# A change to a kernel

A Trainium2 kernel in Tile for eight cores. Each change is traced through the code before it is run; then its result is given, and at the end why.

## The inputs

From the reference program:

~~~python
kernel_name = 'mk_seq_postln_d1_jaxref_r8_d7400a'
~~~

The reference program's inputs, by name, type and shape, before any split over the cores:

~~~text
L0_attn_x: bfloat16 [4, 512, 128]
L0_attn_qkv_w: bfloat16 [384, 128]
L0_attn_qkv_b: bfloat16 [384]
L0_attn_fc_w: bfloat16 [128, 128]
L0_attn_fc_b: bfloat16 [128]
L0_ffn_w1_w: bfloat16 [512, 128]
L0_ffn_w1_s: bfloat16 [512]
L0_ffn_w2_w: bfloat16 [512, 128]
L0_ffn_w2_s: bfloat16 [512]
L0_ffn_h1_w: bfloat16 [512, 512]
L0_ffn_h1_s: bfloat16 [512]
L0_ffn_h2_w: bfloat16 [512, 512]
L0_ffn_h2_s: bfloat16 [512]
L0_ffn_w3_w: bfloat16 [128, 512]
L0_ffn_w3_s: bfloat16 [128]
~~~

## The kernel

This version passes the check below.

~~~python
import contextlib
import math
import concourse.bass as bass
import concourse.tile as tile
from concourse import mybir
from concourse.libnrt import ArmIdentity
from concourse.kernels.custom_comms.operand import get_peer_info
AF = mybir.ActivationFunctionType
OP = mybir.AluOpType
AX = mybir.AxisListType
ENG = mybir.EngineType
F32 = mybir.dt.float32
BF = mybir.dt.bfloat16
SCALE = 8 ** -0.5
EPS = 1e-5
SHIFT = 70.0 / SCALE
ARMS = 128
GROW = 1.0234375
L_MIN = 1e-34
def input_shard_spec():
    batch = ("core_a", "core_b")
    spec = {"L0_attn_x": (batch, None, None)}
    for n in ("w1", "w2"):
        spec[f"L0_ffn_{n}_w"] = (batch, None)
        spec[f"L0_ffn_{n}_s"] = (batch,)
    for n in ("h1", "h2"):
        spec[f"L0_ffn_{n}_w"] = (batch, "hbm")
        spec[f"L0_ffn_{n}_s"] = (batch,)
    return spec
def _rank_addr(arm, r):
    want = arm.logical - arm.logical % 8 + r
    for k in range(ARMS):
        a = ArmIdentity(k, n=ARMS)
        if a.logical == want and a.pa.rid == arm.pa.rid:
            return a.pa
    raise ValueError(want)
def kernel(tc, ins, outs):
    nc = tc.nc
    out = outs[0]
    with tc.sbuf_pool(name="cst", bufs=1) as cst, tc.sbuf_pool(name="wrk", bufs=2) as wrk, \
            tc.sbuf_pool(name="pp", bufs=1) as pp, \
            tc.psum_pool(name="ps", bufs=2) as ps:
        order = {ENG.PE, ENG.Activation, ENG.DVE, ENG.Pool, ENG.SP}
        k = _Kernel(tc, nc, ins, cst, wrk, ps, pp)
        with contextlib.ExitStack() as spool:
            k.pss = spool.enter_context(tc.psum_pool(name="pss", bufs=2))
            with tc.manual_schedule(engines=order):
                k.start()
                k.front()
            with tc.manual_schedule(engines={ENG.Activation}):
                k.attend()
                spool.close()
                k.clear()
                with tc.collective(replica_groups=[list(range(8))], shared_outs=[k.every[:]], sems=1) as cc, \
                        tc.psum_pool(name="pst", bufs=4, reuse_waits="tile") as k.pst:
                    k.cc = cc
                    k.tail()
        o2 = out[:, :, :].rearrange("b (r p t) e -> p (b r) t e", r=2, p=128)
        nc.sync.dma_start(out=o2[:, 0], in_=k.mine[:])
        nc.sync.dma_start(out=o2[:, 1:8], in_=k.every[:, 1:8])
class _Kernel:
    def __init__(self, tc, nc, ins, cst, wrk, ps, pp):
        self.tc, self.nc, self.ins, self.cst, self.wrk, self.ps, self.pp = tc, nc, ins, cst, wrk, ps, pp
    def c(self, shape, name, dt=BF):
        return self.cst.tile(shape, dt, name=name)
    def ld(self, eng, shape, name, src):
        t = self.c(shape, name)
        eng.dma_start(out=t[:], in_=src)
        return t
    def start(self):
        nc, ins, g, v = self.nc, self.ins, self.nc.gpsimd, self.nc.vector
        self.hb = nc.tensor.partition_id() % 2
        x = ins["L0_attn_x"]
        self.xk = self.ld(nc.sync, [128, 2, 2, 128], "xk", x[0, :, :].rearrange("(h p t) d -> p h t d", h=2, p=128))
        self.wn = self.ld(nc.scalar, [96, 4, 128], "wn", ins["L0_attn_qkv_w"][:, :].rearrange("(c p) d -> p c d", p=96))
        nc.scalar.preload_act_table_set("natural_log_exp_and_others")
        col = lambda n: ins[n].rearrange("(p o) -> p o", p=128)
        self.brow0 = self.ld(nc.sync, [1, 384], "brow0", ins["L0_attn_qkv_b"].rearrange("(o e) -> o e", o=1))
        self.raw = self.c([128, 768], "raw")
        self.sraw = self.c([128, 4], "sraw")
        o = 0
        for i, n in enumerate(("w1", "w2", "h1", "h2")):
            w = ins[f"L0_ffn_{n}_w"]
            nc.sync.dma_start(out=self.raw[:, o:o + w.shape[1]], in_=w[:, :])
            o += w.shape[1]
        for i, n in enumerate(("w1", "w2", "h1", "h2")):
            nc.sync.dma_start(out=self.sraw[:, i:i + 1], in_=col(f"L0_ffn_{n}_s"))
        self.s3 = self.ld(nc.sync, [128, 1], "s3", col("L0_ffn_w3_s"))
        self.n3 = self.ld(nc.sync, [128, 512], "n3", ins["L0_ffn_w3_w"][:, :])
        self.vb = self.c([128, 1], "vb")
        nc.sync.dma_start(out=self.vb[:], in_=ins["L0_attn_qkv_b"].rearrange("(h s j) -> h j s", s=3, j=8)[:, :, 2])
        self.fcw = self.ld(nc.sync, [128, 128], "fcw", ins["L0_attn_fc_w"][:, :])
        self.fcb = self.ld(nc.sync, [128, 1], "fcb", col("L0_attn_fc_b"))
        self.zz = self.c([128, 512], "zz")
        v.memset(self.zz[:], 0.0)
        self.wTp = self.c([128, 2, 8, 32], "wTp")
        v.memset(self.wTp[:], 0.0)
        self.bpad = self.c([1, 8, 32], "bpad")
        v.memset(self.bpad[:], 0.0)
        v.memset(self.bpad[:, :, 16:18], -SHIFT)
        self.one1 = self.c([1, 128], "one1")
        v.memset(self.one1[:], 1.0)
        self.every = self.c([128, 8, 2, 128], "every")
        self.mine = self.c([128, 2, 128], "mine")
        self.x1T = self.c([128, 256], "x1T")
        self.r2 = [self.c([128, 2, 256], f"r2{i}") for i in range(2)]
        self.pt3 = [self.c([128, 1024], f"p{i}") for i in range(3)]
        self.ident = ident = self.c([128, 128], "ident")
        g.memset(ident[:], 0.0)
        hm = self.hm = self.c([128, 4, 2], "hm", F32)
        g.memset(hm[:], 1.0)
        spr = self.c([128, 4, 2], "spr", F32)
        g.memset(spr[:], 0.0)
        self.selN = self.c([128, 4, 32], "selN")
        g.memset(self.selN[:], 0.0)
        g.affine_select(out=ident[:], in_=ident[:], compare_op=OP.not_equal, fill=1.0, base=0,
                        pattern=[[-1, 128]], channel_multiplier=1)
        g.affine_select(out=hm[:], in_=hm[:], compare_op=OP.is_ge, fill=0.0, base=0,
                        pattern=[[-32, 4], [-8, 2]], channel_multiplier=1)
        g.affine_select(out=hm[:], in_=hm[:], compare_op=OP.is_ge, fill=0.0, base=7,
                        pattern=[[32, 4], [8, 2]], channel_multiplier=-1)
        g.affine_select(out=spr[:], in_=spr[:], compare_op=OP.not_equal, fill=1.0, base=-16,
                        pattern=[[-32, 4], [-1, 2]], channel_multiplier=1)
        g.tensor_scalar(self.selN[:, :, 16:18], hm[:], GROW, None, op0=OP.mult)
        self.tiny = self.c([128, 1], "tiny", F32)
        g.memset(self.tiny[:], 1e-30)
        self.eps = self.c([128, 1], "eps", F32)
        g.memset(self.eps[:], EPS)
        self.onesc = self.c([128, 1], "onesc")
        g.memset(self.onesc[:], 1.0)
        self.lm = self.c([128, 3], "lm", F32)
        self.lrow = self.c([1, 16, 9], "lrow")
        g.memset(self.lrow[:], 0.0)
        g.memset(self.lrow[:, :, 8:9], 1e-37)
        self.nhalf = self.c([128, 1], "nhalf", F32)
        g.memset(self.nhalf[:], -0.5)
        self.vaug = self.c([128, 4, 16, 9], "vaug")
        g.memset(self.vaug[:, :, :, 8:9], 1.0)
        hs = self.c([128, 8], "hs")
        g.tensor_tensor(hs[:], hm[:].rearrange("p g j -> p (g j)"), spr[:].rearrange("p g j -> p (g j)"), op=OP.add)
        self.mk = self.c([128, 8, 128], "mk")
        g.tensor_copy(self.mk[:], hs[:].unsqueeze(2).to_broadcast([128, 8, 128]))
        self.kneg = self.c([128, 1], "kneg", F32)
        v.tensor_reduce(out=self.kneg[:], in_=spr[:].rearrange("p g j -> p (g j)"), axis=AX.X, op=OP.add, negate=True)
    def dummy(self, k, n=256):
        for _ in range(k):
            self.nc.tensor.matmul(self.dm[:, 0:n], lhsT=self.zz[:, 0:128], rhs=self.zz[:, 0:n], start=True, stop=True)
    def front(self):
        nc, ps, wrk, v, a, pe = self.nc, self.ps, self.wrk, self.nc.vector, self.nc.scalar, self.nc.tensor
        ident, wTp, vaug = self.ident, self.wTp, self.vaug
        self.dmk = None
        self.sp, self.pt, self.o, self.ab, self.on, self.y, self.oT, self.x1 = {}, {}, {}, {}, {}, {}, {}, {}
        self.dm = ps.tile([128, 512], F32, name="dm", tag="o")
        pe.matmul(self.dm[:, 0:256], lhsT=self.zz[:, 0:128], rhs=self.zz[:, bass.ds(self.hb * 256, 256)], start=True, stop=True)
        self.dummy(3)
        xp = ps.tile([128, 512], BF, name="xp", tag="m")
        for i in range(4):
            pe.transpose(xp[:, i * 128:(i + 1) * 128], self.xk[:, i // 2, i % 2, :], ident[:])
        self.xT = xT = self.c([128, 576], "xT")
        v.memset(xT[:, 512:576], 0.0)
        v.tensor_copy(xT[:, 0:512], xp[:])
        a.copy(self.bpad[:, :, 0:16].rearrange("o h (a j) -> o h a j", a=2),
               self.brow0[:].rearrange("o (h a s j) -> o s h a j", a=2, s=3, j=8)[:, 0])
        wp = [ps.tile([128, 192], BF, name="wp0", tag="m"), self.pss.tile([128, 192], BF, name="wp1", tag="s")]
        for i in range(4):
            pe.transpose(wp[i // 2][:, 96 * (i % 2):96 * (i % 2) + 96], self.wn[:, i, :], ident[0:96, 0:96])
        qp0 = ps.tile([128, 258], F32, name="qp0", tag="o")
        for i in range(2):
            pe.matmul(qp0[:, 256 + i:257 + i], lhsT=self.bpad[:, 4 * i:4 * i + 4].rearrange("o g r -> o (g r)"),
                      rhs=self.one1[:, 0:1], start=True, stop=True)
        wpv = [w[:].rearrange("d (h a s j) -> d s h a j", a=2, s=3, j=8) for w in wp]
        wto = lambda q, i: wTp[:, q, 4 * i:4 * i + 4, 0:16].rearrange("d h (a j) -> d h a j", a=2)
        v.tensor_copy(wto(1, 0), wpv[0][:, 1])
        a.copy(wto(0, 0), wpv[0][:, 0])
        v.tensor_copy(wto(1, 1), wpv[1][:, 1])
        v.tensor_copy(wto(0, 1), wpv[1][:, 0])
        bcol = self.bcol = self.c([128, 2], "bcol", F32)
        v.tensor_copy(bcol[:], qp0[:, 256:258])
        wTv = self.c([128, 128], "wTv")
        for i in range(2):
            a.copy(wTv[:, 64 * i:64 * i + 64].rearrange("d (h j) -> d h j", j=8),
                   wp[i][:].rearrange("d (h s j) -> d s h j", s=3, j=8)[:, 2])
        kT = self.kT = [self.c([128, 512], f"kT{i}") for i in range(2)]
        qm = self.qm = [[self.c([128, 2, 4, 128], f"qm{i}{t}") for t in range(2)] for i in range(2)]
        selN = self.selN[:].rearrange("p g r -> p (g r)")
        def projk(i, dst):
            pe.matmul(dst, lhsT=wTp[:, 1, 4 * i:4 * i + 4].rearrange("d g r -> d (g r)"), rhs=xT[:, 0:512], start=True, stop=True)
        def projq(i, dst):
            pe.matmul(dst, lhsT=wTp[:, 0, 4 * i:4 * i + 4].rearrange("d g r -> d (g r)"),
                      rhs=xT[:, bass.ds(self.hb * 256, 256)], start=True, stop=True)
        def qfin(i, t, src, ct):
            xq = wrk.tile([128, 128], BF, name=f"xq{i}{t}", tag="xq")
            if i == 0:
                v.scalar_tensor_tensor(out=xq[:], in0=src, scalar=bcol[:, 0:1], in1=ct, op0=OP.add, op1=OP.add)
            else:
                v.tensor_tensor(xq[:], src, ct, op=OP.add)
            for hq in range(2):
                v.tensor_tensor(qm[i][t][:, hq], xq[:].unsqueeze(1).to_broadcast([128, 4, 128]),
                                self.mk[:, 4 * hq:4 * hq + 4], op=OP.mult)
        qsq = [self.c([128, 256], f"qsq{i}") for i in range(2)]
        ksq = [self.c([128, 512], f"ksq{i}") for i in range(2)]
        k2 = [self.c([128, 1], f"k2{i}", F32) for i in range(2)]
        kp = self.pss.tile([128, 2, 512], F32, name="kp", tag="s")
        projk(0, kp[:, 0])
        projq(0, qp0[:, 0:256])
        vp = self.pss.tile([128, 2, 512], F32, name="vp", tag="s")
        projk(1, vp[:, 1])
        kn = ps.tile([128, 512], F32, name="kn0", tag="m")
        for w in (slice(0, 256), slice(256, 512)):
            a.activation(ksq[0][:, w], kp[:, 0, w], AF.Square)
            pe.matmul(kn[:, w], lhsT=selN, rhs=ksq[0][:, w], start=True, stop=True)
        a.activation(qsq[0][:], qp0[:, 0:256], AF.Square, bias=bcol[:, 0:1])
        a.activation(kT[0][:], kp[:, 0], AF.Identity, bias=self.kneg[:])
        qn0 = ps.tile([128, 256], F32, name="qn0", tag="m")
        pe.matmul(qn0[:], lhsT=selN, rhs=qsq[0][:], start=True, stop=True)
        v.tensor_reduce(out=k2[0][:], in_=kn[:], axis=AX.X, op=OP.max)
        v.tensor_scalar(kT[1][:], vp[:, 1], self.kneg[:], None, op0=OP.add)
        qp1 = ps.tile([128, 256], F32, name="qp1", tag="m")
        projq(1, qp1[:])
        self.dummy(2)
        for kt in range(4):
            pe.matmul(vp[:, 0, kt * 128:(kt + 1) * 128], lhsT=xT[:, kt * 128:(kt + 1) * 128], rhs=wTv[:], start=True, stop=True)
        lq = [self.c([128, 128], f"lq{t}", F32) for t in range(2)]
        ct = [self.c([128, 128], f"ct{t}") for t in range(2)]
        for t in range(2):
            a.activation(lq[t][:], qn0[:, 128 * t:128 * t + 128], AF.Ln, bias=self.tiny[:], scale=k2[0][:])
            a.activation(ct[t][:], lq[t][:], AF.Exp, scale=0.5)
        a.copy(vaug[:, :, :, 0:8], vp[:, 0].rearrange("p (k h j) -> p k h j", k=4, j=8))
        a.activation(ksq[1][:], kT[1][:], AF.Square)
        self.consts2()
        self.dummy(2)
        self.wprep()
        qfin(0, 0, qp0[:, 0:128], ct[0][:])
        self.S(0)
        self.S(1)
        self.oinit(0)
        self.wevac()
        qs1 = self.c([128, 256], "qs1", F32)
        v.tensor_scalar(qs1[:], qp1[:], bcol[:, 1:2], None, op0=OP.add)
        v.tensor_tensor(qsq[1][:], qs1[:], qs1[:], op=OP.mult)
        kn1 = ps.tile([128, 512], F32, name="kn1", tag="m")
        pe.matmul(kn1[:], lhsT=selN, rhs=ksq[1][:], start=True, stop=True)
        qn1 = ps.tile([128, 256], F32, name="qn1", tag="m")
        pe.matmul(qn1[:], lhsT=selN, rhs=qsq[1][:], start=True, stop=True)
        v.tensor_reduce(out=k2[1][:], in_=kn1[:], axis=AX.X, op=OP.max)
        qk1 = self.c([128, 256], "qk1", F32)
        v.tensor_scalar(qk1[:], qn1[:], k2[1][:], 1e-30, op0=OP.mult, op1=OP.add)
        qfin(0, 1, qp0[:, 128:256], ct[1][:])
        self.share()
        self.attend = lambda: self._attend(locals_)
        locals_ = dict(qfin=qfin, qk1=qk1, qs1=qs1)
    def _attend(self, d):
        ps, v, a, pe = self.ps, self.nc.vector, self.nc.scalar, self.nc.tensor
        qfin, qk1, qs1 = (d[n] for n in "qfin qk1 qs1".split())
        ct1 = self.c([128, 256], "ct1")
        def guard_s1():
            a.activation(qk1[:], qk1[:], AF.Ln)
            a.activation(ct1[:], qk1[:], AF.Exp, scale=0.5)
        def qfin1(t):
            return lambda: qfin(1, t, qs1[:, 128 * t:128 * t + 128], ct1[:, 128 * t:128 * t + 128])
        acts = {2: guard_s1}
        fill = {
            2: [qfin1(0)], 3: [self.fcprep], 4: [qfin1(1)], 5: [self.bprep], 6: [self.w3prep],
            8: [lambda: self.ypre(0)], 9: [lambda: self.norm(0), lambda: self.low(0)],
            10: [lambda: self.onT(0)], 11: [lambda: self.fc(0), lambda: self.ln1(0), lambda: self.norm(1), lambda: self.low(1)],
            12: [lambda: self.onT(1)], 13: [lambda: self.ypre(1), lambda: self.fc(1), lambda: self.ln1(1)],
            14: [lambda: self.x1t(0), lambda: self.keep(1)],
        }
        with self.tc.manual_schedule(engines={ENG.PE, ENG.Activation}):
            for n in range(16):
                self.EX(n)
                if n in acts:
                    acts[n]()
                if n + 2 < 16:
                    self.S(n + 2)
                self.AV(n)
                for f in fill.get(n, []):
                    f()
    def tail(self):
        a = self.nc.scalar
        a.preload_act_table_set("gelu_and_others")
        self.norm(2)
        self.x1t(1)
        self.ypre(2)
        self.onT(2)
        self.fc(2)
        self.low(2)
        self.l12(0)
        self.flag()
        def late():
            with self.tc.high_priority():
                self.ln1(2)
                self.x1t(2)
        g0 = self.glu(0, late)
        p0 = self.hl(0, "h1", g0)
        self.l12(1)
        g1 = self.glu(1)
        r0 = self.gelu(0, "h1", p0)
        p1 = self.hl(1, "h1", g1)
        p0 = self.hl(0, "h2", r0)
        r1 = self.gelu(1, "h1", p1)
        self.gelu(0, "h2", p0)
        p1 = self.hl(1, "h2", r1)
        f0 = self.fin(0)
        self.gelu(1, "h2", p1)
        self.ln2(0, f0)
        self.count()
        f1 = self.fin(1)
        self.ln2(1, f1)
        self.redo()
        self.send()
    def clear(self):
        e = self.every[:].rearrange("p r t d -> p (r t d)")
        self.nc.gpsimd.tensor_scalar(e[:, 0:512], self.allw[:, 7, 0:512], 0.0, None, op0=OP.mult)
        for w in range(1, 4):
            self.nc.gpsimd.tensor_copy(e[:, 512 * w:512 * w + 512], e[:, 0:512])
    def flag(self):
        nc, wrk, ps = self.nc, self.wrk, self.ps
        cp = ps.tile([1, 1], F32, name="cp", tag="m")
        ok = wrk.tile([128, 3], BF, name="ok", tag="ok")
        nc.vector.tensor_scalar(ok[:], self.lm[:], L_MIN, None, op0=OP.is_ge)
        for t in range(3):
            nc.tensor.matmul(cp[:], lhsT=self.onesc[:], rhs=ok[:, t:t + 1], start=(t == 0), stop=(t == 2))
        self.cnt = wrk.tile([1, 1], mybir.dt.int32, name="cnt", tag="cnt")
        nc.vector.tensor_copy(self.cnt[:], cp[:])
    def count(self):
        engines = [ENG.PE, ENG.Activation, ENG.DVE, ENG.Pool]
        self.good = self.nc.values_load(self.cnt[0:1, 0:1], engines=engines, min_val=0, max_val=384)
    def redo(self):
        tc, nc, wrk = self.tc, self.nc, self.wrk
        mine2 = self.c([128, 2, 128], "mine2")
        with tc.If(self.good < 384):
            for t in range(3):
                self.exact(t)
                self.norm(t, paired=False)
                self.ypre(t)
                self.onT(t, paired=False)
                self.fc(t)
                self.lnx(t, self.y[t], "a")
                self.diag(t, self.rx)
                nc.vector.tensor_copy(self.x1[t][:], self.y[t][:, 0:128])
                self.x1t(t)
            for t in range(2):
                self.l12(t)
                r = self.gelu(t, "h1", self.hl(t, "h1", self.glu(t)))
                self.gelu(t, "h2", self.hl(t, "h2", r))
            for t in range(2):
                f = self.fin(t)
                self.lnx(t, f, "b")
                nc.vector.tensor_scalar(mine2[:, t], f[:, 0:128], self.rx[:], None, op0=OP.mult)
            nc.gpsimd.tensor_copy(self.mine[:], mine2[:])
    def lnx(self, t, y, nm):
        nc, wrk = self.nc, self.wrk
        j2 = wrk.tile([128, 129], BF, name=f"xj{nm}{t}", tag="j2")
        self.rx = wrk.tile([128, 1], F32, name=f"rx{nm}{t}", tag="rs")
        nc.scalar.activation(j2[:], y[:], AF.Square, scale=128 ** -0.5, accum_out=self.rx[:])
        nc.scalar.activation(self.rx[:], self.rx[:], AF.Ln)
        nc.scalar.activation(self.rx[:], self.rx[:], AF.Exp, scale=-0.5)
    def exact(self, t):
        nc, wrk, pe, v = self.nc, self.wrk, self.nc.tensor, self.nc.vector
        o = self.o[t] = self.ps.tile([128, 512], F32, name=f"xo{t}", tag="o")
        ov = o[:, 0:144].rearrange("p (h j) -> p h j", j=9)
        for st in range(2):
            qp = self.ps.tile([128, 128], F32, name=f"xqp{t}{st}", tag="m")
            pe.matmul(qp[:], lhsT=self.wTp[:, 0, 4 * st:4 * st + 4].rearrange("d g r -> d (g r)"),
                      rhs=self.xT[:, bass.ds(self.hb * 256 + self.off[t], 128)], start=True, stop=True)
            qs = wrk.tile([128, 128], BF, name=f"xqs{t}{st}", tag="xqs")
            v.tensor_scalar(qs[:], qp[:], self.bcol[:, st:st + 1], SCALE, op0=OP.add, op1=OP.mult)
            qh = wrk.tile([128, 8, 128], BF, name=f"xqh{t}{st}", tag="xqh")
            v.tensor_tensor(qh[:], qs[:].unsqueeze(1).to_broadcast([128, 8, 128]),
                            self.hm[:].rearrange("p g j -> p (g j)").unsqueeze(2).to_broadcast([128, 8, 128]), op=OP.mult)
            for i in range(0, 8, 2):
                nm = wrk.tile([128, 2], F32, name=f"xm{t}{st}{i}", tag="xm")
                p = wrk.tile([128, 2, 512], BF, name=f"xp{t}{st}{i}", tag="xp")
                tp = self.pst.tile([128, 2, 4, 128], BF, name=f"xt{t}{st}{i}", tag="t")
                pT = wrk.tile([128, 2, 4, 128], BF, name=f"xpT{t}{st}{i}", tag="xpT")
                for j in range(2):
                    s = self.pst.tile([128, 512], F32, name=f"xs{t}{st}{i}{j}", tag="t")
                    pe.matmul(s[:], lhsT=qh[:, i + j], rhs=self.kT[st][:], start=True, stop=True)
                    v.tensor_reduce(out=nm[:, j:j + 1], in_=s[:], axis=AX.X, op=OP.max, negate=True)
                    nc.scalar.activation(p[:, j], s[:], AF.Exp, bias=nm[:, j:j + 1])
                    for k in range(4):
                        pe.transpose(tp[:, j, k], p[:, j, 128 * k:128 * k + 128], self.ident[:])
                v.tensor_copy(pT[:], tp[:])
                for j in range(2):
                    h = 8 * st + i + j
                    for k in range(4):
                        pe.matmul(ov[:, h], lhsT=pT[:, j, k], rhs=self.vaug[:, k, h], start=(k == 0 and h == 0),
                                  stop=(k == 3), skip_group_check=True)
    def consts2(self):
        g, s = self.nc.gpsimd, self
        s.cen = s.c([128, 128], "cen")
        g.tensor_scalar(s.cen[:], s.ident[:], 1.0 / 128, None, op0=OP.subtract)
        s.cen2 = s.c([128, 128], "cen2")
        g.tensor_scalar(s.cen2[:], s.cen[:], 2.0, None, op0=OP.mult)
        s.wt = {}
        f = s.c([128, 4], "sf", F32)
        g.tensor_copy(f[:], s.sraw[:])
        s.ws = s.c([128, 768], "ws")
        for i, (lo, hi) in enumerate(((0, 128), (128, 256), (256, 512), (512, 768))):
            g.tensor_scalar(s.ws[:, lo:hi], s.raw[:, lo:hi], f[:, i:i + 1], 0.5 if i == 1 else 1.0, op0=OP.mult, op1=OP.mult)
        f3 = s.c([128, 1], "sf3", F32)
        g.tensor_copy(f3[:], s.s3[:])
        s.w3s = s.c([128, 512], "ws3")
        g.tensor_scalar(s.w3s[:], s.n3[:], f3[:], None, op0=OP.mult)
        s.dup = s.c([128, 64], "dup")
        g.tensor_tensor(s.dup[:], s.ident[:, 0:64], s.ident[:, 64:128], op=OP.add)
        s.onz = [s.c([128, 16, 8], f"onz{i}") for i in range(2)]
        s.oTz = [s.c([128, 128], f"oTz{i}") for i in range(2)]
        for z in s.onz + s.oTz:
            g.memset(z[:], 0.0)
    def wprep(self):
        nc = self.nc
        p = self.ps.tile([128, 5, 128], BF, name="pw", tag="m")
        nc.tensor.transpose(p[:, 0], self.ws[:, bass.ds(self.hb * 128, 128)], self.ident[:])
        for i in range(4):
            nc.tensor.transpose(p[:, 1 + i], self.ws[:, 256 + 128 * i:384 + 128 * i], self.ident[:])
        self.myw = self.c([128, 640], "myw")
        self.pw = p
    def wevac(self):
        self.nc.vector.tensor_copy(self.myw[:], self.pw[:].rearrange("p i f -> p (i f)"))
    def share(self):
        tc = self.tc
        self.allw = self.c([128, 8, 640], "allw")
        with tc.collective(replica_groups=[list(range(8))], shared_outs=[self.allw[:]], sems=1) as cc:
            cc.remote_dma_broadcast_einops(self.allw[:], self.myw[:], remote_sem=cc.sems[0], repeat="R p f -> S p R f")
            cc.wait_inc(cc.sems[0], 16, acquire=[self.allw[:]])
    def w12(self, i, c):
        return self.allw[:, 2 * c + i, 0:128]
    def wh(self, name, k, c):
        o = (128 if name == "h1" else 384) + 128 * (k % 2)
        return self.allw[:, 2 * c + k // 2, o:o + 128]
    off = (0, 128, 192)
    col = (slice(0, 128), slice(128, 192), slice(192, 256))
    batch = (slice(0, 192), slice(192, 256))
    chunks = [(0, 0, h, k) for h in (0, 1) for k in (0, 1)] + [(1, 0, 0, 0), (1, 0, 0, 1)] + \
        [(0, 1, h, k) for h in (0, 1) for k in (0, 1)] + [(t, st, 0, k) for t, st in ((1, 1), (2, 0), (2, 1)) for k in (0, 1)]
    def S(self, n):
        t, st, hq, kp = self.chunks[n]
        sp = self.sp[n] = self.pss.tile([128, 1024], F32, name=f"s{n}", tag="s")
        qm = self.qm[st]
        for kk in range(2):
            k0 = (2 * kp + kk) * 128
            dst = sp[:, 512 * kk:512 * kk + 512]
            if t == 0:
                rhs = qm[0][:, hq]
                dst = dst.rearrange("p (h q) -> p h q", h=4)
            else:
                o = self.off[t] - 128
                rhs = qm[1][:].rearrange("p a g q -> p (a g) q")[:, :, o:o + 64]
                dst = dst.rearrange("p (h q) -> p h q", h=8)
            self.nc.tensor.matmul(dst, lhsT=self.kT[st][:, k0:k0 + 128], rhs=rhs, start=True, stop=True)
    def EX(self, n):
        self.pt[n] = self.pt3[n % 3]
        self.nc.scalar.activation(self.pt[n][:], self.sp[n][:], AF.Exp, scale=SCALE)
    def oinit(self, t):
        self.o[t] = self.ps.tile([128, 512], F32, name=f"o{t}", tag="o")
        self.nc.tensor.matmul(self.o[t][:, 0:144], lhsT=self.one1[:, 0:128], rhs=self.lrow[:].rearrange("o h j -> o (h j)"),
                              start=True, stop=False, skip_group_check=True)
    def keep(self, k):
        if self.dmk is None:
            self.dmk = self.ps.tile([128, 512], F32, name="dmk", tag="o")
        for _ in range(k):
            self.nc.tensor.matmul(self.dmk[:], lhsT=self.zz[:, 0:128], rhs=self.zz[:], start=True, stop=True)
    def AV(self, n):
        t, st, hq, kp = self.chunks[n]
        if t not in self.o:
            self.oinit(t)
        ov = self.o[t][:, 0:144].rearrange("p (h j) -> p h j", j=9)
        step = 2 if t else 1
        for kk in range(2):
            for i in range(4):
                h = 8 * st + 4 * hq + step * i
                kt = 2 * kp + kk
                q0 = 512 * kk + 128 * i
                self.nc.tensor.matmul(ov[:, h:h + step], lhsT=self.pt[n][:, q0:q0 + 128], rhs=self.vaug[:, kt, h:h + step],
                                      start=False, stop=(kt == 3), skip_group_check=True)
    def fcprep(self):
        nc, ps = self.nc, self.ps
        fp = ps.tile([128, 128], F32, name="fp", tag="m")
        nc.tensor.matmul(fp[:], lhsT=self.fcw[:], rhs=self.cen[:], start=True, stop=True)
        fcT = self.wt["fc"] = self.c([128, 128], "fcT")
        nc.vector.tensor_copy(fcT[:], fp[:])
    def bprep(self):
        nc, ps = self.nc, self.ps
        bp = ps.tile([1, 128], F32, name="bp", tag="m")
        nc.tensor.matmul(bp[:], lhsT=self.vb[:], rhs=self.wt["fc"][:], start=True, stop=False)
        nc.tensor.matmul(bp[:], lhsT=self.fcb[:], rhs=self.cen[:], start=False, stop=True)
        self.brow = self.c([1, 128], "brow")
        nc.vector.tensor_copy(self.brow[:], bp[:])
    def w3prep(self):
        nc = self.nc
        p = self.ps.tile([128, 4, 128], F32, name="p3", tag="m")
        w3 = self.w3s
        for k in range(4):
            nc.tensor.matmul(p[:, k], lhsT=w3[:, 128 * k:128 * k + 128], rhs=self.cen[:], start=True, stop=True)
        w = self.wt["3"] = self.c([128, 4, 128], "T3")
        nc.vector.tensor_copy(w[:], p[:])
    def norm(self, t, paired=True):
        nc, wrk = self.nc, self.wrk
        ov = self.o[t][:, 0:144].rearrange("p (h j) -> p h j", j=9)
        rc = wrk.tile([128, 16, 1], F32, name=f"rc{t}", tag="rc")
        nc.vector.reciprocal(rc[:], ov[:, :, 8:9])
        if t and paired:
            on = self.on[t] = self.onz[t - 1]
            for i in range(2):
                r = slice(64 * i, 64 * i + 64)
                nc.vector.tensor_tensor(on[r, i::2], ov[r, i::2, 0:8], rc[r, i::2].to_broadcast([64, 8, 8]), op=OP.mult)
        else:
            on = self.on[t] = wrk.tile([128, 16, 8], BF, name=f"on{t}", tag="on")
            nc.vector.tensor_tensor(on[:], ov[:, :, 0:8], rc[:].to_broadcast([128, 16, 8]), op=OP.mult)
    def low(self, t):
        ov = self.o[t][:, 0:144].rearrange("p (h j) -> p h j", j=9)
        self.nc.vector.tensor_reduce(out=self.lm[:, t:t + 1], in_=ov[:, :, 8], axis=AX.X, op=OP.min)
    def ypre(self, t):
        nc, ps = self.nc, self.ps
        y = self.y[t] = ps.tile([128, 129], F32, name=f"y{t}", tag="m")
        nc.vector.memset(y[:, 128:129], (128 * EPS) ** 0.5)
        nc.tensor.matmul(y[:, 0:128], lhsT=self.xT[:, bass.ds(self.hb * 256 + self.off[t], 128)], rhs=self.cen2[:],
                         start=True, stop=False)
        nc.tensor.matmul(y[:, 0:128], lhsT=self.one1[:, 0:128], rhs=self.brow[:], start=False, stop=False)
    def onT(self, t, paired=True):
        nc, wrk, ps = self.nc, self.wrk, self.ps
        on = self.on[t][:].rearrange("p h j -> p (h j)")
        if t and paired:
            tp = ps.tile([128, 64], F32, name=f"tp{t}", tag="m")
            nc.tensor.matmul(tp[:], lhsT=on, rhs=self.dup[:], start=True, stop=True)
            self.oT[t] = self.oTz[t - 1]
            nc.vector.tensor_copy(self.oT[t][:, 0:64], tp[:])
        else:
            tp = ps.tile([128, 128], BF, name=f"tp{t}", tag="m")
            nc.tensor.transpose(tp[:], on, self.ident[:])
            self.oT[t] = wrk.tile([128, 128], BF, name=f"oT{t}", tag="oT")
            nc.vector.tensor_copy(self.oT[t][:], tp[:])
    def fc(self, t):
        self.nc.tensor.matmul(self.y[t][:, 0:128], lhsT=self.oT[t][:], rhs=self.wt["fc"][:], start=False, stop=True)
    def rstd(self, t, y, nm):
        nc, wrk = self.nc, self.wrk
        j2 = wrk.tile([128, 129], BF, name=f"j{nm}{t}", tag="j2")
        ss = wrk.tile([128, 1], F32, name=f"ss{nm}{t}", tag="ss")
        nc.scalar.activation(j2[:], y[:], AF.Square, scale=128 ** -0.5, accum_out=ss[:])
        rs = wrk.tile([128, 1], F32, name=f"rs{nm}{t}", tag="rs")
        nc.gpsimd.tensor_tensor(rs[:], ss[:], self.nhalf[:], op=OP.pow)
        ys = wrk.tile([128, 128], BF, name=f"ys{nm}{t}", tag="ys")
        nc.scalar.copy(ys[:], y[:, 0:128])
        return rs, ys
    def diag(self, t, rs):
        self.x1[t] = self.wrk.tile([128, 128], BF, name=f"ys{t}", tag="ys")
        self.dg = self.wrk.tile([128, 128], BF, name=f"dg{t}", tag="dg")
        self.nc.vector.tensor_scalar(self.dg[:], self.ident[:], rs[:], None, op0=OP.mult)
    def ln1(self, t):
        nc, wrk = self.nc, self.wrk
        if t < 2:
            st = wrk.tile([128, 6], F32, name=f"st{t}", tag="st")
            nc.vector.bn_stats(st[:], self.y[t][:, 0:128])
            mv = wrk.tile([128, 2], F32, name=f"mv{t}", tag="mv")
            nc.vector.bn_aggr(mv[:], st[:])
            rs = wrk.tile([128, 1], F32, name=f"rs{t}", tag="rs")
            nc.gpsimd.tensor_scalar(mv[:, 1:2], mv[:, 1:2], EPS, None, op0=OP.add)
            nc.gpsimd.tensor_tensor(rs[:], mv[:, 1:2], self.nhalf[:], op=OP.pow)
            ys = wrk.tile([128, 128], BF, name=f"ys{t}", tag="ys")
            nc.vector.tensor_copy(ys[:], self.y[t][:, 0:128])
        else:
            rs, ys = self.rstd(t, self.y[t], "a")
        self.diag(t, rs)
        self.x1[t] = ys
    def x1t(self, t):
        nc, ps, w = self.nc, self.ps, 64 if t else 128
        tp = ps.tile([128, 128], F32, name=f"xtp{t}", tag="m")
        nc.tensor.matmul(tp[:, 0:w], lhsT=self.x1[t][:], rhs=self.dg[:, 0:w], start=True, stop=True)
        nc.vector.tensor_copy(self.x1T[:, self.col[t]], tp[:, 0:w])
    def l12(self, t):
        w = self.batch[t].stop - self.batch[t].start
        a = [self.pst.tile([128, 2, w], F32, name=f"a{t}{hf}", tag="t") for hf in range(2)]
        if t == 0:
            b = [self.pst.tile([128, 2, w], F32, name=f"b{t}{hf}", tag="t") for hf in range(2)]
            b = [x[:] for x in b]
        else:
            b = self.ps.tile([128, 4, w], F32, name=f"b{t}", tag="m")
            b = [b[:, 0:2], b[:, 2:4]]
        for i, dst, hf in ((0, a[0], 0), (0, a[1], 1), (1, b[0], 0), (1, b[1], 1)):
            for c in range(2):
                self.nc.tensor.matmul(dst[:, c], lhsT=self.w12(i, 2 * hf + c), rhs=self.x1T[:, self.batch[t]], start=True, stop=True)
        self.ab[t] = a, b, w
    def glu(self, t, hook=None):
        nc, wrk = self.nc, self.wrk
        a, b, w = self.ab[t]
        new = lambda n, hf, dt: wrk.tile([128, 2, w], dt, name=f"{n}{t}{hf}", tag=f"{n}{hf}{t}")
        th = [new("th", hf, F32) for hf in range(2)]
        u, bs, gt = ([new(n, hf, BF) for hf in range(2)] for n in ("u", "bs", "g"))
        def tanh(hf):
            nc.scalar.activation(th[hf][:], a[hf][:], AF.Tanh, scale=0.5)
        def side(hf):
            nc.scalar.copy(bs[hf][:], b[hf])
        def prod1(hf):
            nc.vector.scalar_tensor_tensor(out=u[hf][:], in0=th[hf][:], scalar=1.0, in1=a[hf][:], op0=OP.add, op1=OP.mult)
        def prod2(hf):
            nc.vector.tensor_tensor(gt[hf][:], u[hf][:], bs[hf][:], op=OP.mult)
        tanh(0), tanh(1), side(0)
        if hook:
            hook()
        side(1)
        prod1(0), prod1(1), prod2(0), prod2(1)
        return gt
    def hl(self, t, name, src):
        w = self.batch[t].stop - self.batch[t].start
        ps = [self.pst.tile([128, 2, w], F32, name=f"h{name}{t}{hf}", tag="t") for hf in range(2)]
        for ks, hf in (((0, 1), 0), ((0, 1), 1), ((2, 3), 0), ((2, 3), 1)):
            for k in ks:
                for c in range(2):
                    self.nc.tensor.matmul(ps[hf][:, c], lhsT=self.wh(name, k, 2 * hf + c),
                                          rhs=src[k // 2][:, k % 2], start=(k == 0 and c == 0),
                                          stop=(k == 3), skip_group_check=True)
        return ps
    def gelu(self, t, name, p):
        w = self.batch[t].stop - self.batch[t].start
        rs = []
        for hf in range(2):
            if name == "h1":
                r = self.wrk.tile([128, 2, w], BF, name=f"r{name}{t}{hf}", tag=f"r{name}{hf}{t}")
                rs.append(r)
                dst = r[:]
            else:
                dst = self.r2[hf][:, :, self.batch[t]]
            self.nc.scalar.activation(dst, p[hf][:], AF.Gelu)
        return rs
    def fin(self, t):
        nc = self.nc
        tok = slice(128 * t, 128 * t + 128)
        f = self.ps.tile([128, 129], F32, name=f"f{t}", tag="o")
        nc.vector.memset(f[:, 128:129], (128 * EPS) ** 0.5)
        nc.tensor.matmul(f[:, 0:128], lhsT=self.x1T[:, tok], rhs=self.cen[:], start=True, stop=False)
        for k in range(4):
            nc.tensor.matmul(f[:, 0:128], lhsT=self.r2[k // 2][:, k % 2, tok], rhs=self.wt["3"][:, k], start=False, stop=(k == 3))
        return f
    def ln2(self, t, f):
        nc, wrk = self.nc, self.wrk
        rs, fs = self.rstd(t, f, "b")
        nc.vector.tensor_scalar(self.mine[:, t], fs[:], rs[:], None, op0=OP.mult)
    def send(self):
        tc, cc, every, mine = self.tc, self.cc, self.every, self.mine
        for arm in tc.SwitchCoreId([ENG.Pool], n=ARMS):
            r = arm.logical % 8
            if r != 0:
                pi = get_peer_info(arm.pa, _rank_addr(arm, 0))
                cc.remote_dma(every[:, r], mine[:], remote_sem=cc.sems[0], pid=pi.peer_pid,
                              routing_id=pi.peer_routing_id, dma_engine_mask=pi.peer_dma_mask)
            else:
                tot = sum(bin(get_peer_info(_rank_addr(arm, k), arm.pa).peer_dma_mask).count("1") for k in range(1, 8))
                cc.wait_entry_barrier(synchronizes=[every[:]])
                cc.wait_inc(cc.sems[0], tot, acquire=[every[:]])
~~~

## The check

Each version is built for the chip and then run in the instruction-level simulator with its race detector on. The run must end, and the outputs must be finite and agree with the reference within bounds. A version can fail by a data race, a semaphore race, a deadlock, NaN or inf, wrong values, a read of memory that it has not written, or a refusal by the build. The simulator fills memory that was never written with NaN and refuses most reads of bytes that still belong to an earlier tile. Tile gives a tile its slot at its first write; tiles of one tag take their slots in the order in which the code first writes them, while other ready work may be reordered; a deadlock over slots is found when the kernel is built.

## Change 1, to the kernel above

~~~diff
--- before.py
+++ after.py
@@ -87,10 +87,13 @@
             nc.sync.dma_start(out=self.sraw[:, i:i + 1], in_=col(f"L0_ffn_{n}_s"))
         self.s3 = self.ld(nc.sync, [128, 1], "s3", col("L0_ffn_w3_s"))
         self.n3 = self.ld(nc.sync, [128, 512], "n3", ins["L0_ffn_w3_w"][:, :])
-        self.vb = self.c([128, 1], "vb")
-        nc.sync.dma_start(out=self.vb[:], in_=ins["L0_attn_qkv_b"].rearrange("(h s j) -> h j s", s=3, j=8)[:, :, 2])
+        self.vb = self.c([128, 128], "vb")
+        self.fcb = self.c([128, 128], "fcb")
+        for z in (self.vb, self.fcb):
+            v.memset(z[:], 0.0)
+        nc.sync.dma_start(out=self.vb[:, 0:1], in_=ins["L0_attn_qkv_b"].rearrange("(h s j) -> h j s", s=3, j=8)[:, :, 2])
         self.fcw = self.ld(nc.sync, [128, 128], "fcw", ins["L0_attn_fc_w"][:, :])
-        self.fcb = self.ld(nc.sync, [128, 1], "fcb", col("L0_attn_fc_b"))
+        nc.sync.dma_start(out=self.fcb[:, 0:1], in_=col("L0_attn_fc_b"))
         self.zz = self.c([128, 512], "zz")
         v.memset(self.zz[:], 0.0)
         self.wTp = self.c([128, 2, 8, 32], "wTp")
@@ -129,9 +132,12 @@
         self.onesc = self.c([128, 1], "onesc")
         g.memset(self.onesc[:], 1.0)
         self.lm = self.c([128, 3], "lm", F32)
-        self.lrow = self.c([1, 16, 9], "lrow")
+        self.lrow = self.c([128, 16, 9], "lrow")
         g.memset(self.lrow[:], 0.0)
-        g.memset(self.lrow[:, :, 8:9], 1e-37)
+        g.memset(self.lrow[0:1, :, 8:9], 1e-37)
+        self.row01 = self.c([128, 128], "row01")
+        g.memset(self.row01[:], 0.0)
+        g.memset(self.row01[0:2], 1.0)
         self.nhalf = self.c([128, 1], "nhalf", F32)
         g.memset(self.nhalf[:], -0.5)
         self.vaug = self.c([128, 4, 16, 9], "vaug")
@@ -149,7 +155,7 @@
         nc, ps, wrk, v, a, pe = self.nc, self.ps, self.wrk, self.nc.vector, self.nc.scalar, self.nc.tensor
         ident, wTp, vaug = self.ident, self.wTp, self.vaug
         self.dmk = None
-        self.sp, self.pt, self.o, self.ab, self.on, self.y, self.oT, self.x1 = {}, {}, {}, {}, {}, {}, {}, {}
+        self.sp, self.pt, self.o, self.ab, self.on, self.y, self.oT, self.x1, self.dg = {}, {}, {}, {}, {}, {}, {}, {}, {}
         self.dm = ps.tile([128, 512], F32, name="dm", tag="o")
         pe.matmul(self.dm[:, 0:256], lhsT=self.zz[:, 0:128], rhs=self.zz[:, bass.ds(self.hb * 256, 256)], start=True, stop=True)
         self.dummy(3)
@@ -259,14 +265,22 @@
         def qfin1(t):
             return lambda: qfin(1, t, qs1[:, 128 * t:128 * t + 128], ct1[:, 128 * t:128 * t + 128])
         acts = {2: guard_s1}
+        def bias():
+            self.bprep()
+            qfin1(0)()
+            self.bevac()
+        def ys():
+            self.yalloc()
+            for t in range(3):
+                self.ypre(t)
         fill = {
-            2: [qfin1(0)], 3: [self.fcprep], 4: [qfin1(1)], 5: [self.bprep], 6: [self.w3prep],
-            8: [lambda: self.ypre(0)], 9: [lambda: self.norm(0), lambda: self.low(0)],
-            10: [lambda: self.onT(0)], 11: [lambda: self.fc(0), lambda: self.ln1(0), lambda: self.norm(1), lambda: self.low(1)],
-            12: [lambda: self.onT(1)], 13: [lambda: self.ypre(1), lambda: self.fc(1), lambda: self.ln1(1)],
-            14: [lambda: self.x1t(0), lambda: self.keep(1)],
+            1: [self.fcprep], 2: [bias], 3: [self.w3prep], 4: [qfin1(1)], 6: [ys],
+            9: [lambda: self.norm(0), lambda: self.low(0)],
+            10: [lambda: self.onT(0)], 11: [lambda: self.fc(0), lambda: self.norm(1), lambda: self.stats(0), lambda: self.low(1)],
+            12: [lambda: self.onT(1), lambda: self.diag(0, self.rs)], 13: [lambda: self.fc(1), lambda: self.ln1(1)],
+            14: [lambda: self.x1t(0), lambda: self.keep(1), lambda: self.x1t(1)],
         }
-        with self.tc.manual_schedule(engines={ENG.PE, ENG.Activation}):
+        with self.tc.manual_schedule(engines={ENG.PE, ENG.Activation, ENG.DVE, ENG.Pool}):
             for n in range(16):
                 self.EX(n)
                 if n in acts:
@@ -280,8 +294,6 @@
         a = self.nc.scalar
         a.preload_act_table_set("gelu_and_others")
         self.norm(2)
-        self.x1t(1)
-        self.ypre(2)
         self.onT(2)
         self.fc(2)
         self.low(2)
@@ -316,13 +328,13 @@
             self.nc.gpsimd.tensor_copy(e[:, 512 * w:512 * w + 512], e[:, 0:512])
     def flag(self):
         nc, wrk, ps = self.nc, self.wrk, self.ps
-        cp = ps.tile([1, 1], F32, name="cp", tag="m")
+        cp = self.cp
         ok = wrk.tile([128, 3], BF, name="ok", tag="ok")
         nc.vector.tensor_scalar(ok[:], self.lm[:], L_MIN, None, op0=OP.is_ge)
         for t in range(3):
-            nc.tensor.matmul(cp[:], lhsT=self.onesc[:], rhs=ok[:, t:t + 1], start=(t == 0), stop=(t == 2))
+            nc.tensor.matmul(cp, lhsT=self.onesc[:], rhs=ok[:, t:t + 1], start=(t == 0), stop=(t == 2))
         self.cnt = wrk.tile([1, 1], mybir.dt.int32, name="cnt", tag="cnt")
-        nc.vector.tensor_copy(self.cnt[:], cp[:])
+        nc.vector.tensor_copy(self.cnt[:], cp)
     def count(self):
         engines = [ENG.PE, ENG.Activation, ENG.DVE, ENG.Pool]
         self.good = self.nc.values_load(self.cnt[0:1, 0:1], engines=engines, min_val=0, max_val=384)
@@ -330,6 +342,7 @@
         tc, nc, wrk = self.tc, self.nc, self.wrk
         mine2 = self.c([128, 2, 128], "mine2")
         with tc.If(self.good < 384):
+            self.yalloc()
             for t in range(3):
                 self.exact(t)
                 self.norm(t, paired=False)
@@ -338,7 +351,9 @@
                 self.fc(t)
                 self.lnx(t, self.y[t], "a")
                 self.diag(t, self.rx)
-                nc.vector.tensor_copy(self.x1[t][:], self.y[t][:, 0:128])
+                x1 = wrk.tile([128, 128], BF, name=f"xx1{t}", tag="ys")
+                nc.vector.tensor_copy(x1[:], self.y[t][:, 0:128])
+                self.x1[t] = x1[:]
                 self.x1t(t)
             for t in range(2):
                 self.l12(t)
@@ -353,7 +368,7 @@
         nc, wrk = self.nc, self.wrk
         j2 = wrk.tile([128, 129], BF, name=f"xj{nm}{t}", tag="j2")
         self.rx = wrk.tile([128, 1], F32, name=f"rx{nm}{t}", tag="rs")
-        nc.scalar.activation(j2[:], y[:], AF.Square, scale=128 ** -0.5, accum_out=self.rx[:])
+        nc.scalar.activation(j2[:], y[:, 0:129], AF.Square, scale=128 ** -0.5, accum_out=self.rx[:])
         nc.scalar.activation(self.rx[:], self.rx[:], AF.Ln)
         nc.scalar.activation(self.rx[:], self.rx[:], AF.Exp, scale=-0.5)
     def exact(self, t):
@@ -387,12 +402,17 @@
                     for k in range(4):
                         pe.matmul(ov[:, h], lhsT=pT[:, j, k], rhs=self.vaug[:, k, h], start=(k == 0 and h == 0),
                                   stop=(k == 3), skip_group_check=True)
+    @staticmethod
+    def bf(val):
+        m, e = math.frexp(val)
+        return math.ldexp(round(m * 256) / 256, e)
     def consts2(self):
         g, s = self.nc.gpsimd, self
         s.cen = s.c([128, 128], "cen")
         g.tensor_scalar(s.cen[:], s.ident[:], 1.0 / 128, None, op0=OP.subtract)
-        s.cen2 = s.c([128, 128], "cen2")
-        g.tensor_scalar(s.cen2[:], s.cen[:], 2.0, None, op0=OP.mult)
+        s.cen2 = s.c([128, 130], "cen2")
+        g.memset(s.cen2[:, 128:130], 0.0)
+        g.tensor_scalar(s.cen2[:, 0:128], s.cen[:], 2.0, None, op0=OP.mult)
         s.wt = {}
         f = s.c([128, 4], "sf", F32)
         g.tensor_copy(f[:], s.sraw[:])
@@ -403,6 +423,16 @@
         g.tensor_copy(f3[:], s.s3[:])
         s.w3s = s.c([128, 512], "ws3")
         g.tensor_scalar(s.w3s[:], s.n3[:], f3[:], None, op0=OP.mult)
+        s.brow = s.c([128, 130], "brow")
+        g.memset(s.brow[:, 128:130], 0.0)
+        for c, val in ((128, (128 * EPS) ** 0.5), (129, 128 * EPS * 32)):
+            hi = s.bf(val)
+            g.memset(s.brow[0:2, c:c + 1], val - hi)
+            g.memset(s.brow[0:1, c:c + 1], hi)
+        s.ys = [s.c([128, 130], f"ys{t}") for t in range(2)]
+        for y in s.ys:
+            g.memset(y[:, 128:129], 0.0)
+            g.memset(y[:, 129:130], 1 / 32)
         s.dup = s.c([128, 64], "dup")
         g.tensor_tensor(s.dup[:], s.ident[:, 0:64], s.ident[:, 64:128], op=OP.add)
         s.onz = [s.c([128, 16, 8], f"onz{i}") for i in range(2)]
@@ -455,7 +485,7 @@
         self.nc.scalar.activation(self.pt[n][:], self.sp[n][:], AF.Exp, scale=SCALE)
     def oinit(self, t):
         self.o[t] = self.ps.tile([128, 512], F32, name=f"o{t}", tag="o")
-        self.nc.tensor.matmul(self.o[t][:, 0:144], lhsT=self.one1[:, 0:128], rhs=self.lrow[:].rearrange("o h j -> o (h j)"),
+        self.nc.tensor.matmul(self.o[t][:, 0:144], lhsT=self.row01[:], rhs=self.lrow[:].rearrange("o h j -> o (h j)"),
                               start=True, stop=False, skip_group_check=True)
     def keep(self, k):
         if self.dmk is None:
@@ -483,11 +513,12 @@
         nc.vector.tensor_copy(fcT[:], fp[:])
     def bprep(self):
         nc, ps = self.nc, self.ps
-        bp = ps.tile([1, 128], F32, name="bp", tag="m")
+        bp = ps.tile([128, 128], F32, name="bp", tag="m")
         nc.tensor.matmul(bp[:], lhsT=self.vb[:], rhs=self.wt["fc"][:], start=True, stop=False)
         nc.tensor.matmul(bp[:], lhsT=self.fcb[:], rhs=self.cen[:], start=False, stop=True)
-        self.brow = self.c([1, 128], "brow")
-        nc.vector.tensor_copy(self.brow[:], bp[:])
+        self.bp = bp
+    def bevac(self):
+        self.nc.vector.tensor_copy(self.brow[:, 0:128], self.bp[:])
     def w3prep(self):
         nc = self.nc
         p = self.ps.tile([128, 4, 128], F32, name="p3", tag="m")
@@ -512,63 +543,62 @@
     def low(self, t):
         ov = self.o[t][:, 0:144].rearrange("p (h j) -> p h j", j=9)
         self.nc.vector.tensor_reduce(out=self.lm[:, t:t + 1], in_=ov[:, :, 8], axis=AX.X, op=OP.min)
+    def yalloc(self):
+        yb = self.ps.tile([128, 512], F32, name="y", tag="m")
+        self.y = {t: yb[:, 130 * t:130 * t + 130] for t in range(3)}
+        self.cp = yb[0:1, 400:401]
+        sc = self.ps.tile([128, 512], F32, name="scr", tag="m")
+        self.tp = {0: sc[:, 0:128], 1: sc[:, 256:320], 2: sc[:, 384:448]}
+        self.xtp = {0: sc[:, 128:256], 1: sc[:, 320:384], 2: sc[:, 448:512]}
     def ypre(self, t):
-        nc, ps = self.nc, self.ps
-        y = self.y[t] = ps.tile([128, 129], F32, name=f"y{t}", tag="m")
-        nc.vector.memset(y[:, 128:129], (128 * EPS) ** 0.5)
-        nc.tensor.matmul(y[:, 0:128], lhsT=self.xT[:, bass.ds(self.hb * 256 + self.off[t], 128)], rhs=self.cen2[:],
+        nc, y = self.nc, self.y[t]
+        nc.tensor.matmul(y, lhsT=self.xT[:, bass.ds(self.hb * 256 + self.off[t], 128)], rhs=self.cen2[:],
                          start=True, stop=False)
-        nc.tensor.matmul(y[:, 0:128], lhsT=self.one1[:, 0:128], rhs=self.brow[:], start=False, stop=False)
+        nc.tensor.matmul(y, lhsT=self.row01[:], rhs=self.brow[:], start=False, stop=False)
     def onT(self, t, paired=True):
-        nc, wrk, ps = self.nc, self.wrk, self.ps
+        nc, wrk, tp = self.nc, self.wrk, self.tp[t]
         on = self.on[t][:].rearrange("p h j -> p (h j)")
-        if t and paired:
-            tp = ps.tile([128, 64], F32, name=f"tp{t}", tag="m")
-            nc.tensor.matmul(tp[:], lhsT=on, rhs=self.dup[:], start=True, stop=True)
-            self.oT[t] = self.oTz[t - 1]
-            nc.vector.tensor_copy(self.oT[t][:, 0:64], tp[:])
-        else:
-            tp = ps.tile([128, 128], BF, name=f"tp{t}", tag="m")
-            nc.tensor.transpose(tp[:], on, self.ident[:])
-            self.oT[t] = wrk.tile([128, 128], BF, name=f"oT{t}", tag="oT")
-            nc.vector.tensor_copy(self.oT[t][:], tp[:])
+        oT = self.oT[t] = self.oTz[t - 1] if t else wrk.tile([128, 128], BF, name=f"oT{t}", tag="oT")
+        w = 64 if t else 128
+        nc.tensor.matmul(tp, lhsT=on, rhs=self.dup[:] if t and paired else self.ident[:, 0:w], start=True, stop=True)
+        nc.vector.tensor_copy(oT[:, 0:w], tp)
     def fc(self, t):
         self.nc.tensor.matmul(self.y[t][:, 0:128], lhsT=self.oT[t][:], rhs=self.wt["fc"][:], start=False, stop=True)
     def rstd(self, t, y, nm):
         nc, wrk = self.nc, self.wrk
         j2 = wrk.tile([128, 129], BF, name=f"j{nm}{t}", tag="j2")
         ss = wrk.tile([128, 1], F32, name=f"ss{nm}{t}", tag="ss")
-        nc.scalar.activation(j2[:], y[:], AF.Square, scale=128 ** -0.5, accum_out=ss[:])
-        rs = wrk.tile([128, 1], F32, name=f"rs{nm}{t}", tag="rs")
-        nc.gpsimd.tensor_tensor(rs[:], ss[:], self.nhalf[:], op=OP.pow)
+        nc.scalar.activation(j2[:], y[:, 0:129], AF.Square, scale=128 ** -0.5, accum_out=ss[:])
+        rs = self.pow(t, ss, nm)
         ys = wrk.tile([128, 128], BF, name=f"ys{nm}{t}", tag="ys")
         nc.scalar.copy(ys[:], y[:, 0:128])
-        return rs, ys
+        return rs, ys[:]
+    def pow(self, t, ss, nm):
+        rs = self.wrk.tile([128, 1], F32, name=f"rs{nm}{t}", tag="rs")
+        self.nc.gpsimd.tensor_tensor(rs[:], ss[:], self.nhalf[:], op=OP.pow)
+        return rs
     def diag(self, t, rs):
-        self.x1[t] = self.wrk.tile([128, 128], BF, name=f"ys{t}", tag="ys")
-        self.dg = self.wrk.tile([128, 128], BF, name=f"dg{t}", tag="dg")
-        self.nc.vector.tensor_scalar(self.dg[:], self.ident[:], rs[:], None, op0=OP.mult)
-    def ln1(self, t):
+        dg = self.dg[t] = self.wrk.tile([128, 128], BF, name=f"dg{t}", tag="dg")
+        self.nc.vector.tensor_scalar(dg[:], self.ident[:], rs[:], None, op0=OP.mult)
+    def stats(self, t):
         nc, wrk = self.nc, self.wrk
         if t < 2:
-            st = wrk.tile([128, 6], F32, name=f"st{t}", tag="st")
-            nc.vector.bn_stats(st[:], self.y[t][:, 0:128])
-            mv = wrk.tile([128, 2], F32, name=f"mv{t}", tag="mv")
-            nc.vector.bn_aggr(mv[:], st[:])
-            rs = wrk.tile([128, 1], F32, name=f"rs{t}", tag="rs")
-            nc.gpsimd.tensor_scalar(mv[:, 1:2], mv[:, 1:2], EPS, None, op0=OP.add)
-            nc.gpsimd.tensor_tensor(rs[:], mv[:, 1:2], self.nhalf[:], op=OP.pow)
-            ys = wrk.tile([128, 128], BF, name=f"ys{t}", tag="ys")
-            nc.vector.tensor_copy(ys[:], self.y[t][:, 0:128])
+            ys = self.ys[t]
+            nc.vector.tensor_copy(ys[:, 0:128], self.y[t][:, 0:128])
+            ss = wrk.tile([128, 1], F32, name=f"ss{t}", tag="ss")
+            j = wrk.tile([128, 130], BF, name=f"j{t}", tag="j")
+            nc.vector.scalar_tensor_tensor(out=j[:], in0=self.y[t], scalar=1 / 128, in1=ys[:], op0=OP.mult, op1=OP.mult,
+                                           accum_out=ss[:])
+            self.x1[t], self.rs = ys[:, 0:128], self.pow(t, ss, "a")
         else:
-            rs, ys = self.rstd(t, self.y[t], "a")
-        self.diag(t, rs)
-        self.x1[t] = ys
+            self.rs, self.x1[t] = self.rstd(t, self.y[t], "a")
+    def ln1(self, t):
+        self.stats(t)
+        self.diag(t, self.rs)
     def x1t(self, t):
-        nc, ps, w = self.nc, self.ps, 64 if t else 128
-        tp = ps.tile([128, 128], F32, name=f"xtp{t}", tag="m")
-        nc.tensor.matmul(tp[:, 0:w], lhsT=self.x1[t][:], rhs=self.dg[:, 0:w], start=True, stop=True)
-        nc.vector.tensor_copy(self.x1T[:, self.col[t]], tp[:, 0:w])
+        nc, tp, w = self.nc, self.xtp[t], 64 if t else 128
+        nc.tensor.matmul(tp, lhsT=self.x1[t], rhs=self.dg[t][:, 0:w], start=True, stop=True)
+        nc.vector.tensor_copy(self.x1T[:, self.col[t]], tp)
     def l12(self, t):
         w = self.batch[t].stop - self.batch[t].start
         a = [self.pst.tile([128, 2, w], F32, name=f"a{t}{hf}", tag="t") for hf in range(2)]
~~~

### Trace

1. The hunks in order.
- start: `vb` and `fcb` become [128,128], DVE-zeroed, with DMAs into column 0. `lrow` becomes 128 rows, and `row01` is new.
- front and `_attend`: `self.dg` becomes a dict, `fill` is reordered, and DVE and Pool join the inner manual schedule. All three `ypre` calls move to n=6.
- tail, flag and redo: `cp` is a column of the y bank, `yalloc` is called, and `x1` entries become APs.
- consts2: `cen2` grows to 130 columns. `brow` [128,130] and `ys` [128,130] twice are new.
- oinit, bprep, bevac: the contraction covers 128 rows, and the evacuation is split off.
- yalloc, ypre, onT, stats, x1t: one "m" bank holds y0, y1, y2 and cp, and a second "m" bank holds the scratch slices. LN1 statistics come from a fused product.

2. New bias operands. `v.memset(z[:], 0.0)` covers both tiles before the DMAs fill `[:, 0:1]`, so every byte is written and the overlap is a tracked tile dependency. In `bprep`, `lhsT=self.vb[:]` gives 128 output rows, with row 0 the bias and the others 0. `bp` is [128,128] F32, 512 bytes, inside one bank. Both matmuls name the same region, first `start=True`, then `start=False`, with nothing between. This closes.

3. Are the constants in `brow` right? For column 128, `g.memset(s.brow[0:2, c:c + 1], val - hi)` is followed by row 0 = hi. Row 0 holds hi and row 1 holds the remainder. `row01` has ones in rows 0 and 1, so the product is hi + lo. `bevac` writes only columns 0:128, where rows 1 to 127 of bp are zero. Column 129 gives 128·EPS·32; with `ys` column 129 = 1/32 and `scalar=1 / 128`, it contributes EPS. Column 128 meets a zero in `ys`. In `rstd`, `y[:, 0:129]` squares column 128 with scale 1/√128 and also gives EPS. Both variance formulas hold. `lrow` places 1e-37 in row 0 only, so `oinit` gives the same seed.

4. Fill order. `guard_s1` is in `acts[2]`, run before `fill[2]`, so `ct1` exists for `qfin1(0)`. `fcprep` at n=1 sets `wt["fc"]` before `bprep` at n=2. S(6), issued at n=4, reads `qm[1][0]`, written at n=2. S(10), issued at n=8, reads `qm[1][1]` for t=1, written at n=4. The order closes.

5. Could tag "m" (two slots) deadlock? fp, bp and p3 are each evacuated before the tiles after them need their slots. y is first written at n=6, and scr at n=10 by `onT(0)`. The next "m" tile is `b1` in `l12(1)`. By then y's last readers, `flag` and `ln1(2)`, and scr's last user, `x1t(2)`, are already coded. Nothing before `b1` needs a third slot. In tag "o", o2 at AV(12) follows `norm(0)` and `low(0)` at n=9, while dmk at n=14 follows `norm(1)` and `low(1)` at n=11. No cycle appears.

6. Which columns share the y bank? `yb` is [128,512] F32, exactly 2 KiB. Slices: y0 = 0:130, y1 = 130:260, y2 = 260:390, cp = 400. All are on all four quadrants, except cp on partition 0. They are disjoint, so data does not overlap. The question is the written bits. The Trainium skill's PSUM page states that a matmul with the first flag clears the bits of the whole 2 KiB bank on the quadrants it writes, not only of its own columns, and that a later matmul without the flag overwrites where the bit is clear.

7. The sequence by hand, `ys()` at n=6:
- ypre(0), first matmul `start=True`: bank bits cleared, bits 0:130 set, y0 = 2·centred x. Second matmul `start=False`: adds brow.
- ypre(1), first matmul `start=True`: bits of 0:512 cleared, then 130:260 set. y0 keeps its data but its bits are 0.
- ypre(2), first matmul `start=True`: bits cleared again, 260:390 set. y0 and y1 both have bits 0.
At n=11 `fc(0)` runs `matmul(self.y[t][:, 0:128], ..., start=False, stop=True)`. Bits 0:128 are 0, so it overwrites: y0[:,0:128] is the attention projection alone, and the residual 2x and the bias row are lost. At n=13 `fc(1)` does the same to 130:258, because fc(0) set only bits 0:128. `fc(2)` meets bits 260:388 still set and adds correctly.

8. Does anything between n=6 and n=11 restore the bits? The matmuls there go to s, o and scr tiles in other banks. VectorE writes do not alter bits. The manual schedule lists PE, so the three `ypre` calls stay in code order ahead of `fc(0)`. PE matmuls complete in program order. The suspicion is confirmed on every schedule.

9. Does it become NaN first? The bytes of y0 and y1 are all written; columns 128:130 keep their constants since `fc` names 0:128 only. `stats(0)` therefore gets a finite positive sum and `pow` is finite. `x1t(0)` sends a normalised vector without x into `x1T[:, 0:128]`, and `x1t(1)` into 128:192. That is 192 of 256 tokens on every core. The low-denominator flag reads `lm`, from o, so it does not send the kernel into `redo` to repair this.

10. Is `cp` harmful? `flag` starts its group at column 400 after `fc(2)`, when all y sums are finished. Only bits are cleared, so y2 data remains for `rstd`. This closes. Within `redo`, only `onT(t)` stands between `ypre(t)` and `fc(t)`, and it writes the scratch bank, so that path would add correctly.

11. Scratch bank: `tp` and `xtp` use closed single-matmul groups (`start=True, stop=True`), so bit clearing there costs nothing. The slices 0:128, 128:256, 256:320, 320:384, 384:448 and 448:512 are disjoint. PE writes against DVE reads in one bank belong to one tile and are serialised. `onT` now uses an F32 identity matmul instead of a transpose, legal for PSUM. The STT in `stats` has one PSUM input and one SBUF input, within the one-PSUM-input limit.

12. Might a group check refuse it first? `ypre` and `fc` pass no `skip_group_check`, and three groups stand open in one bank. What that check tests is not in the printed lines, so the verdict does not lean on it; a refusal remains a possible alternative.

13. Weighing: races, slots and never-written reads closed. One fault is certain: the start flags of ypre(1) and ypre(2) strip y0 and y1 of their written bits, so `fc(0)` and `fc(1)` overwrite the residual. The forecast is finite but wrong output for three quarters of the tokens.

Verdict before the run: it gives wrong values (chance of passing: 4 in 100).

### Result

The version deadlocked.

~~~text
concourse.bass_interp.DeadlockException: Deadlock detected!
Tile xqp10_1116 (needed by I-1117, InstMatmult from kernel.py::380) is waiting for a slot of tag 'm' of pool 'ps' (bufs=2); all of that tag's slots are held by scr_848, y_847.
If the tiles on a line above must be live at the same time, raise bufs= for their tag or give some of them another tag.
Core 0, ins I-1119, InstTensorScalarPtr from kernel.py::383 deadlocked waiting for instruction I-1117, InstMatmult from kernel.py::380 to complete in instruction I-1119
Core 0, ins I-1121, InstTensorTensor from kernel.py::385 deadlocked waiting for instruction I-1119, InstTensorScalarPtr from kernel.py::383 to complete in instruction I-1121
Core 0, ins I-1127, InstMatmult from kernel.py::394 deadlocked waiting for instruction I-1121, InstTensorTensor from kernel.py::385 to complete in instruction I-1127
Core 0, ins I-1128, InstTensorReduce from kernel.py::395 deadlocked waiting for instruction I-1127, InstMatmult from kernel.py::394 to complete in instruction I-1128
Core 0, ins I-1129, InstActivation from kernel.py::396 deadlocked waiting for instruction I-1128, InstTensorReduce from kernel.py::395 to complete in instruction I-1129
Core 0, ins I-1130, InstMatmult from kernel.py::398 deadlocked waiting for instruction I-1129, InstActivation from kernel.py::396 to complete in instruction I-1130
Core 0, ins I-1130, InstMatmult from kernel.py::398 deadlocked waiting for instruction I-1127, InstMatmult from kernel.py::394 to start in instruction I-1130
Core 0, ins I-1131, InstMatmult from kernel.py::398 deadlocked waiting for instruction I-1129, InstActivation from kernel.py::396 to complete in instruction I-1131
Core 0, ins I-1131, InstMatmult from kernel.py::398 deadlocked waiting for instruction I-1130, InstMatmult from kernel.py::398 to start in instruction I-1131
Core 0, ins I-1131, InstMatmult from kernel.py::398 deadlocked
~~~

## Trying a fix

Tile xqp10, the first tag-"m" tile of `exact(1)`, finds both slots held by y_847 and scr_848. `redo` calls `self.yalloc()` once before its loop. In round 0, `ypre(0)` first writes y and `onT(0)` first writes scr. Rounds 1 and 2 use both again, but only after `exact(1)`, whose query projection needs a third slot. The message is cut after I-1131. If each round takes fresh banks, the old ones are released. Step 7's fault stands behind this one: later start flags clear the written bits of y0 and y1 while their groups are open. All eight PSUM banks are occupied there, so each group must close before the next starts; the hoist of `ypre` is the faulty line.

~~~diff
--- before.py
+++ after.py
@@ -270,13 +270,11 @@
             qfin1(0)()
             self.bevac()
-        def ys():
-            self.yalloc()
-            for t in range(3):
-                self.ypre(t)
         fill = {
-            1: [self.fcprep], 2: [bias], 3: [self.w3prep], 4: [qfin1(1)], 6: [ys],
+            1: [self.fcprep], 2: [bias], 3: [self.w3prep], 4: [qfin1(1)], 6: [self.yalloc],
             9: [lambda: self.norm(0), lambda: self.low(0)],
-            10: [lambda: self.onT(0)], 11: [lambda: self.fc(0), lambda: self.norm(1), lambda: self.stats(0), lambda: self.low(1)],
-            12: [lambda: self.onT(1), lambda: self.diag(0, self.rs)], 13: [lambda: self.fc(1), lambda: self.ln1(1)],
+            10: [lambda: self.onT(0)],
+            11: [lambda: self.ypre(0), lambda: self.fc(0), lambda: self.norm(1), lambda: self.stats(0), lambda: self.low(1)],
+            12: [lambda: self.onT(1), lambda: self.diag(0, self.rs)],
+            13: [lambda: self.ypre(1), lambda: self.fc(1), lambda: self.ln1(1)],
             14: [lambda: self.x1t(0), lambda: self.keep(1), lambda: self.x1t(1)],
         }
@@ -295,4 +293,5 @@
         a.preload_act_table_set("gelu_and_others")
         self.norm(2)
+        self.ypre(2)
         self.onT(2)
         self.fc(2)
@@ -343,6 +342,6 @@
         mine2 = self.c([128, 2, 128], "mine2")
         with tc.If(self.good < 384):
-            self.yalloc()
             for t in range(3):
+                self.yalloc()
                 self.exact(t)
                 self.norm(t, paired=False)
~~~

In `redo`, each y and scr bank now has its last use before the next round's `exact`, so two slots suffice. In the main path, `ypre(t)` and `fc(t)` form one closed group; a later start clears only bits, and finished sums keep their data. The chief risk seen is the PE order of the tail: if the `cp` group ran between `ypre(2)` and `fc(2)`, it would clear bits again. Code order speaks against that, so a pass is likelier than not. Chance of passing: 77 in 100.

The patched version passed the check.

The run confirms that the patched version builds and gives right values in the simulator; it was not run on a chip. The patch cures the slot fault but gives up the early `ypre` calls. No run tested that hunk alone, so step 7's fault stays derived. "each group must close before the next starts" is false: one start for the bank, then `start=False`, would also do.

## Why change 1 failed

The rule that decides the case is the stated Tile behaviour: a tile takes its slot at its first write, and the slot is free again only after the tile's last access. Before the change, the separate `y{t}`, `tp{t}` and `xtp{t}` tiles protected `redo`, since all of them were finished within one trip of its loop.

On a chip. The build stops while the instructions are being ordered, so no program exists and nothing reaches a chip.

The trace in hindsight. Step 5 went wrong. Its claim "Nothing before `b1` needs a third slot" stops at the main tail and leaves `redo` uncounted, although the diff adds `self.yalloc()` there. So its conclusion "No cycle appears" is false. Step 10 looked into `redo` only for the written bits, and step 13 counts slots among the things that closed.

Steps 6 to 8 name a second fault, which follows from the PSUM page. No run showed it, because the build stopped first. The patched version keeps clear of it for t = 0 and t = 1 by placing `ypre(t)` just ahead of `fc(t)` in one step of `fill`, where the PE order is manual. For t = 2 both calls stand in `tail`, where it is not.

Step 10 also places `cp` after `fc(2)` by code order, and that holds although the `manual_schedule` around `k.tail()` lists only Activation: both write one bank of one tile, where Tile keeps two TensorE instructions in queue order. The patched version leaves `cp` in the y bank, so the same order holds there. For `redo`, its claim that each trip adds correctly rests on the same order while the three trips shared one bank. In the patched version each trip takes its own y tile, so the start of `ypre(1)` cannot clear a bank in which `fc(0)` is still due.

To carry over. When a change merges per-trip tiles into one tile that spans a loop, count the live slots of its tag in every caller, a conditional fallback included, at each first write of another tile of that tag that falls between two uses of the merged tile.
